# A change to a kernel

A Trainium2 kernel in Tile for eight cores. Each change is traced through the code before it is run; then its result is given, and at the end why.

## The inputs

From the reference program:

~~~python
kernel_name = 'mk_cond_resid_d2_seqx_r2_c85c95'
~~~

The reference program's inputs, by name, type and shape, before any split over the cores:

~~~text
x: bfloat16 [8, 512, 512]
cond_1024: bfloat16 [8, 512]
L0_cond_base_layer: bfloat16 [512, 512]
L0_cond_w1: bfloat16 [512, 512]
L0_cond_b1: bfloat16 [512]
L0_cond_w2: bfloat16 [512, 8192]
L0_cond_b2: bfloat16 [8192]
L0_cond_ln_g: bfloat16 [512]
L0_cond_ln_b: bfloat16 [512]
L1_cond_router_W: bfloat16 [1024, 8]
L1_cond_router_bias: bfloat16 [8]
L1_cond_w1: bfloat16 [512, 1024]
L1_cond_w3: bfloat16 [512, 1024]
L1_cond_w2: bfloat16 [1024, 512]
L1_cond_W1e: bfloat16 [8, 512, 512]
L1_cond_W2e: bfloat16 [8, 512, 512]
~~~

## The kernel

This version passes the check below.

~~~python
import concourse.bass as bass
from concourse import mybir
from concourse.libnrt import PhysicalAddress, get_dma_mask_from_physical, logical_to_physical_core_id
from concourse.masks import make_identity
from concourse.kernels.custom_comms.mesh import tile_mesh_einops_device
BF = mybir.dt.bfloat16
F32 = mybir.dt.float32
I32 = mybir.dt.int32
ACT = mybir.ActivationFunctionType
ALU = mybir.AluOpType
AX = mybir.AxisListType
ET = mybir.EngineType
ALL = ("core_a", "core_b", "hbm")
GROUPS = [list(range(8))]
P = 128
C = 512
NE = 8
SYNC = mybir.DependencyInfo(mybir.DependencyClass.Sync, mybir.DependencyReason.DATA)
NOSYNC = mybir.DependencyInfo(mybir.DependencyClass.NoSync, mybir.DependencyReason.DATA)
def input_shard_spec():
    return {
        "x": (ALL, None, None),
        "L0_cond_w1": (None, ALL),
        "L0_cond_b1": (ALL,),
        "L0_cond_w2": (None, ALL),
        "L0_cond_b2": (ALL,),
    }
def kernel(tc, ins, outs):
    from contextlib import ExitStack
    with ExitStack() as st:
        body(tc, ins, outs[0], st)
def body(tc, ins, out, st):
    from contextlib import ExitStack
    nc = tc.nc
    psum = bass.MemoryType.PSUM
    wp = st.enter_context(tc.tile_pool(name="w", bufs=1))
    kp = st.enter_context(tc.tile_pool(name="k", bufs=1))
    sp = st.enter_context(tc.tile_pool(name="s", bufs=2))
    psO = st.enter_context(tc.tile_pool(name="psO", bufs=2, space=psum))
    psT = st.enter_context(tc.tile_pool(name="psT", bufs=2, space=psum))
    psM = st.enter_context(tc.tile_pool(name="psM", bufs=1, space=psum))
    MM = [psM.tile([P, C], F32, name=f"mm{i}") for i in range(4)]
    early = ExitStack()
    ep = early.enter_context(tc.tile_pool(name="early", bufs=1))
    pid = nc.vector.partition_id()
    ordered = ExitStack()
    ordered.enter_context(tc.manual_schedule(engines={ET.PE, ET.DVE, ET.Activation, ET.SP}))
    cond = ep.tile([8, C], BF, name="cond")
    nc.sync.dma_start(cond[:], ins["cond_1024"][:, :])
    lng = ep.tile([P, 4], BF, name="lng")
    lnb = ep.tile([P, 4], BF, name="lnb")
    b1 = ep.tile([16, 4], BF, name="b1")
    b2 = ep.tile([P, 2, 4], BF, name="b2")
    rW = wp.tile([P, 8, NE], BF, name="rW")
    rb = kp.tile([P, NE], BF, name="rb")
    nc.scalar.dma_start(lng[:], ins["L0_cond_ln_g"][:].rearrange("(p k) -> p k", k=4))
    nc.scalar.dma_start(lnb[:], ins["L0_cond_ln_b"][:].rearrange("(p k) -> p k", k=4))
    nc.scalar.dma_start(b1[:], ins["L0_cond_b1"][:].rearrange("(p k) -> p k", k=4))
    nc.scalar.dma_start(b2[:], ins["L0_cond_b2"][:].rearrange("(n p t) -> p n t", n=2, t=4))
    x_tok = ep.tile([P, 4, C], BF, name="x_tok")
    nc.sync.dma_start(x_tok[:], ins["x"][0].rearrange("(a p) c -> p a c", p=P))
    w1c = ep.tile([P, 4, 64], BF, name="w1c")
    nc.sync.dma_start(w1c[:], ins["L0_cond_w1"][:, :].rearrange("(p k) i -> p k i", k=4))
    base = [ep.tile([P, 2, C], BF, name=f"base{n}") for n in range(2)]
    load_base = lambda n: nc.sync.dma_start(
        base[n][:], ins["L0_cond_base_layer"][n * 256 : (n + 1) * 256, :].rearrange("(a p) c -> p a c", p=P))
    load_base(0)
    w2c = [ep.tile([P, 4, C], BF, name=f"w2c{n}") for n in range(2)]
    def load_w2c(n, ks):
        return nc.sync.dma_start(w2c[n][:, ks], ins["L0_cond_w2"][:, n * C : (n + 1) * C].rearrange("(p k) i -> p k i", k=4)[:, ks])
    load_w2c(0, slice(0, 4))
    load_w2c(1, slice(0, 2))
    nc.scalar.dma_start(rb[:], ins["L1_cond_router_bias"][:].partition_broadcast(P))
    w1 = wp.tile([P, 2, 4, C], BF, name="w1")
    w3 = wp.tile([P, 2, 4, C], BF, name="w3")
    w2 = wp.tile([P, 8, C], BF, name="w2")
    W1e = [wp.tile([P, 2, 4, C], BF, name=f"W1e{i}") for i in range(4)]
    W2e = [wp.tile([P, 4, C], BF, name=f"W2e{e}") for e in range(NE)]
    def load_up(t, name, n):
        return nc.sync.dma_start(t[:, n], ins[name][:, n * C : (n + 1) * C].rearrange("(a p) e -> p a e", p=P))
    ident = kp.tile([P, P], BF, name="ident")
    make_identity(nc, ident[:])
    ones = kp.tile([P, P], BF, name="ones")
    nc.gpsimd.memset(ones[:], 1.0)
    mhalf = kp.tile([8, 1], F32, name="mhalf")
    nc.gpsimd.memset(mhalf[:], -0.5)
    tab = [kp.tile([8, 1], F32, name=f"tab{i}") for i in range(3)]
    nc.scalar.activation(tab[0][:], mhalf[:], ACT.Gelu)
    tri = kp.tile([P, P], BF, name="tri")
    nc.gpsimd.affine_select(out=tri[:], in_=ones[:], compare_op=ALU.is_gt, fill=0.0, base=0,
                            pattern=[[1, P]], channel_multiplier=-1)
    iow = kp.tile([P, NE], F32, name="iow")
    for e in range(NE):
        nc.gpsimd.memset(iow[:, e : e + 1], float(NE - e))
    ioti = ep.tile([P, C], I32, name="ioti")
    nc.gpsimd.iota(ioti[:], pattern=[[1, C]], base=-256, channel_multiplier=0)
    wz = kp.tile([P, C], BF, name="wz")
    nc.vector.memset(wz[:], 0.0)
    st6 = kp.tile([8, 6], F32, name="st6")
    nc.vector.bn_stats(st6[:], cond[:])
    mv = kp.tile([8, 2], F32, name="mv")
    nc.vector.bn_aggr(mv[:], st6[:])
    rstd = kp.tile([8, 1], F32, name="rstd")
    vareps = kp.tile([8, 1], F32, name="vareps")
    nc.vector.tensor_scalar(vareps[:], mv[:, 1:2], 1e-5, None, op0=ALU.add)
    nc.gpsimd.tensor_tensor(rstd[:], vareps[:], mhalf[:], op=ALU.pow)
    ident2 = kp.tile([P, P], BF, name="ident2")
    nc.vector.tensor_scalar(ident2[:], ident[:], 2.0, None, op0=ALU.mult)
    ln = ep.tile([8, C], BF, name="ln")
    nc.vector.tensor_scalar(ln[:], cond[:], mv[:, 0:1], rstd[:], op0=ALU.subtract, op1=ALU.mult)
    def keep_warm(n, scrap=None):
        scrap = scrap or psO.tile([P, C], F32, name="scrap", tag="o")
        for _ in range(n):
            nc.tensor.matmul(scrap[:], lhsT=wz[:, 0:P], rhs=wz[:], start=True, stop=True)
    scrap = psO.tile([P, C], F32, name="scrap", tag="o")
    keep_warm(8, scrap)
    nc.tensor.matmul(scrap[:, 0:256], lhsT=wz[:, 0:P], rhs=wz[:, 0:256], start=True, stop=True)
    pt = psT.tile([P, 4, 8], BF, name="pt", tag="t")
    for k in range(4):
        nc.tensor.transpose(pt[:, k, :], ln[:, k::4], ident[0:8, 0:8])
    aeg = kp.tile([P, 4, 8], F32, name="aeg")
    aeT = kp.tile([P, 4, 8], BF, name="aeT")
    nc.vector.tensor_tensor(aeg[:], pt[:], lng[:].unsqueeze(2).to_broadcast([P, 4, 8]), op=ALU.mult)
    nc.vector.tensor_tensor(aeT[:], aeg[:], lnb[:].unsqueeze(2).to_broadcast([P, 4, 8]), op=ALU.add)
    ptc = psO.tile([P, 4, 8], BF, name="ptc", tag="o")
    for k in range(4):
        nc.tensor.transpose(ptc[:, k, :], cond[:, k * P : (k + 1) * P], ident[0:8, 0:8])
    condT = kp.tile([P, 4, 8], BF, name="condT")
    nc.vector.tensor_copy(condT[:], ptc[:])
    xT = ep.tile([P, 4, C], BF, name="xT")
    hs = kp.tile([16, 4, 8], BF, name="hs")
    def add_identity(n):
        for k in range(2 * n, 2 * n + 2):
            blk = base[n][:, k % 2, k * P : (k + 1) * P]
            nc.vector.tensor_tensor(blk, blk, ident2[:], op=ALU.add)
    sent = []
    def hidden():
        ph = psO.tile([16, 4, 8], F32, name="ph", tag="o")
        for i in range(4):
            for k in range(4):
                nc.tensor.matmul(ph[:, i, :], lhsT=w1c[:, k, i::4], rhs=aeT[:, k, :], start=k == 0, stop=k == 3)
        hb = kp.tile([16, 4, 8], F32, name="hb")
        nc.vector.tensor_tensor(hb[:], ph[:], b1[:].unsqueeze(2).to_broadcast([16, 4, 8]), op=ALU.add)
        sent.append(nc.scalar.activation(hs[:], hb[:], ACT.Gelu))
    for k in range(4):
        if k == 2:
            add_identity(0)
            hidden()
        ptx = psT.tile([P, C], BF, name="ptx", tag="t")
        for a in range(4):
            nc.tensor.transpose(ptx[:, a * P : (a + 1) * P], x_tok[:, a, k * P : (k + 1) * P], ident[:])
        if k % 2:
            nc.scalar.copy(xT[:, k, :], ptx[:])
        else:
            nc.vector.tensor_copy(xT[:, k, :], ptx[:])
    hT = kp.tile([P, 4, 8], BF, name="hT")
    tile_mesh_einops_device(tc, hT[:].rearrange("p i b -> p (i b)"), hs[:].rearrange("p i b -> p (i b)"),
                            repeat="R q f -> S (R q) f", replica_groups=GROUPS, stream="hidden")
    held = load_w2c(1, slice(2, 4))
    tc.add_manual_dep(held.ins, sent[0].ins.name, SYNC, reason="behind the exchange of hT")
    load_base(1)
    nc.sync.dma_start(rW[:], ins["L1_cond_router_W"][:, :].rearrange("(a p) e -> p a e", p=P))
    load_up(w1, "L1_cond_w1", 0)
    iot = kp.tile([P, C], BF, name="iot")
    nc.gpsimd.tensor_copy(iot[:], ioti[:])
    iot0 = kp.tile([P, 256], BF, name="iot0")
    nc.gpsimd.tensor_scalar(iot0[:], ioti[:, 0:256], 256.0, None, op0=ALU.add)
    nc.scalar.activation(tab[1][:], mhalf[:], ACT.Sigmoid)
    px1 = [MM[j][:] for j in range(4)]
    def base_rows(k, js=range(4)):
        for j in js:
            nc.tensor.matmul(px1[j], lhsT=base[k // 2][:, k % 2, j * P : (j + 1) * P], rhs=xT[:, k, :], start=k == 0, stop=False)
    mine = ep.tile([8, 1024], BF, name="mine")
    condB = kp.tile([P, 4, P], BF, name="condB")
    nc.vector.tensor_copy(condB[:], condT[:, :, bass.ds(pid, 1)].to_broadcast([P, 4, P]))
    base_rows(0)
    base_rows(1, (0, 1))
    xb = [kp.tile([P, 4, 8], BF, name=f"xb{n}") for n in range(2)]
    def project(n):
        px = psT.tile([P, 4, 8], F32, name="px", tag="t")
        for t in range(4):
            for i in range(4):
                nc.tensor.matmul(px[:, t, :], lhsT=w2c[n][:, i, t::4], rhs=hT[:, i, :], start=i == 0, stop=i == 3)
        nc.vector.tensor_tensor(xb[n][:], px[:], b2[:, n, :].unsqueeze(2).to_broadcast([P, 4, 8]), op=ALU.add)
    def collect(n):
        pxt = psT.tile([8, 4, P], BF, name="pxt", tag="t")
        for t in range(4):
            nc.tensor.transpose(pxt[:, t, :], xb[n][:, t, :], ident[:])
        to = mine[:, n * C : (n + 1) * C].rearrange("b (p t) -> b t p", t=4)
        nc.vector.tensor_copy(to[:, :, 0:64], pxt[:, :, 0:64])
        return nc.scalar.copy(to[:, :, 64:P], pxt[:, :, 64:P])
    project(0)
    base_rows(1, (2, 3))
    collect(0)
    project(1)
    keep_warm(1)
    release = collect(1)
    add_identity(1)
    xw = ep.tile([8, 1024], BF, name="xw")
    tile_mesh_einops_device(tc, xw[:], mine[:], rearrange="R S c -> S R c", replica_groups=GROUPS)
    base_rows(2)
    pl = psT.tile([P, 4, NE], F32, name="pl", tag="t")
    for k in range(4):
        nc.tensor.matmul(pl[:], lhsT=condB[:, k, :], rhs=rW[:, 4 + k, :].unsqueeze(1).to_broadcast([P, 4, NE]), start=k == 0, stop=False)
    held = load_up(w3, "L1_cond_w3", 0)
    tc.add_manual_dep(held.ins, release.ins.name, SYNC, reason="behind the L0 exchange")
    load_up(w1, "L1_cond_w1", 1)
    load_up(w3, "L1_cond_w3", 1)
    pab = psT.tile([P, 8, 8], BF, name="pab", tag="t")
    for r in range(8):
        nc.tensor.transpose(pab[:, r, :], xw[:, r::8], ident[0:8, 0:8])
    ab = kp.tile([P, 8, 8], BF, name="ab")
    nc.vector.tensor_copy(ab[:], pab[:].rearrange("p r s -> p s r"))
    base_rows(3, (0,))
    uT = kp.tile([8, C], BF, name="uT")
    for n, eng in ((0, nc.scalar.copy), (1, nc.vector.tensor_copy)):
        pu = psO.tile([8, 256], F32, name="pu", tag="o")
        cols = slice(n * 256, (n + 1) * 256)
        for s in range(4):
            nc.tensor.matmul(pu[:], lhsT=ab[:, s, :], rhs=xT[:, s, cols], start=s == 0, stop=s == 3)
        eng(uT[:, cols], pu[:])
        if n == 0:
            pbT = psT.tile([8, 4, P], BF, name="pbT", tag="t")
            for s in range(4):
                nc.tensor.transpose(pbT[:, s, :], ab[:, 4 + s, :], ident[:])
            bT = kp.tile([8, 4, P], BF, name="bT")
            nc.scalar.copy(bT[:], pbT[:])
    base_rows(3, (1, 2, 3))
    x1T = kp.tile([P, 4, C], BF, name="x1T")
    for j in range(4):
        nc.tensor.matmul(px1[j], lhsT=bT[:, j, :], rhs=uT[:], start=False, stop=True)
    for j in range(4):
        if j % 2:
            nc.scalar.copy(x1T[:, j, :], px1[j])
        else:
            nc.vector.tensor_copy(x1T[:, j, :], px1[j])
    x1 = kp.tile([P, 4, 4, P], BF, name="x1")
    for k in (0, 2):
        nc.sync.dma_start_transpose(x1[:, k : k + 2].rearrange("p k a c -> p (k a) c"),
                                    x1T[:, k : k + 2, :].rearrange("p k t -> p (k t)"))
    for e in range(NE):
        nc.sync.dma_start(W1e[e // 2][:, e % 2], ins["L1_cond_W1e"][e].rearrange("(a p) h -> p a h", p=P))
        if e == 3:
            nc.sync.dma_start(w2[:], ins["L1_cond_w2"][:, :].rearrange("(a p) e -> p a e", p=P))
    def load_W2e(es):
        for e in es:
            nc.sync.dma_start(W2e[e][:], ins["L1_cond_W2e"][e].rearrange("(a p) h -> p a h", p=P))
    load_W2e(range(NE))
    def up_rows(acc, w, j, ks):
        n, c = divmod(j, 4)
        for k in ks:
            nc.tensor.matmul(acc[:], lhsT=w[:, n, k, c * P : (c + 1) * P], rhs=x1T[:, k, :], start=k == 0, stop=k == 3)
    for k in range(4):
        for a in range(4):
            nc.tensor.matmul(pl[:, a, :], lhsT=x1T[:, k, a * P : (a + 1) * P], rhs=rW[:, k, :], start=False, stop=a == 3 and k == 3)
        if k in (0, 1):
            up_rows(MM[0], w1, 0, (k,))
    sg = kp.tile([P, 4, NE], F32, name="sg")
    nc.scalar.activation(sg[:], pl[:], ACT.Sigmoid)
    g = kp.tile([P, 8, C], BF, name="g")
    def shared_up(j, between=None, after_all=None):
        pA, pB = MM[2 * (j % 2)], MM[2 * (j % 2) + 1]
        if j == 7:
            pB = psO.tile([P, C], F32, name="pB", tag="o")
        up_rows(pA, w1, j, range(4) if j else (2, 3))
        sA = sp.tile([P, C], BF, name="sA")
        nc.scalar.activation(sA[:], pA[:], ACT.Silu)
        if between:
            between()
        up_rows(pB, w3, j, range(4))
        if j < 4:
            sB = sp.tile([P, C], BF, name="sB")
            nc.scalar.copy(sB[:], pB[:])
            nc.gpsimd.tensor_tensor(g[:, j, :], sA[:], sB[:], op=ALU.mult)
        else:
            nc.vector.tensor_tensor(g[:, j, :], sA[:], pB[:], op=ALU.mult)
        if after_all:
            after_all()
    bc = lambda ap: ap.unsqueeze(2).to_broadcast([P, 4, NE])
    rb4 = rb[:].unsqueeze(1).to_broadcast([P, 4, NE])
    iow4 = iow[:].unsqueeze(1).to_broadcast([P, 4, NE])
    sel = kp.tile([P, 4, NE], F32, name="sel")
    nc.vector.tensor_tensor(sel[:], sg[:], rb4, op=ALU.add)
    mk2 = kp.tile([P, 2, 4, NE], F32, name="mk2")
    mcat = kp.tile([P, 4, 2, NE], BF, name="mcat")
    lt = kp.tile([P, 2, 4, NE], F32, name="lt")
    sv = [kp.tile([P, 4], F32, name=f"v{i}") for i in range(2)]
    sgm = [kp.tile([P, 4, NE], F32, name=f"sgm{i}") for i in range(2)]
    for i in range(2):
        m = kp.tile([P, 4], F32, name=f"m{i}")
        nc.vector.tensor_reduce(m[:], sel[:], axis=AX.X, op=ALU.max)
        eq = kp.tile([P, 4, NE], F32, name=f"eq{i}")
        nc.vector.tensor_tensor(eq[:], sel[:], bc(m[:]), op=ALU.is_equal)
        nc.vector.tensor_tensor(eq[:], eq[:], iow4, op=ALU.mult)
        nc.vector.tensor_reduce(m[:], eq[:], axis=AX.X, op=ALU.max)
        nc.vector.tensor_tensor(mk2[:, i], eq[:], bc(m[:]), op=ALU.is_equal)
        if i == 0:
            nc.vector.scalar_tensor_tensor(sel[:], mk2[:, 0], -1e30, sel[:], op0=ALU.mult, op1=ALU.add)
        nc.vector.tensor_tensor(lt[:, i], iow4, bc(m[:]), op=ALU.is_lt)
    nc.vector.tensor_tensor(mcat[:, :, 0, :], mk2[:, 0], mk2[:, 1], op=ALU.add)
    nc.vector.tensor_tensor(mcat[:, :, 1, :], lt[:, 0], lt[:, 1], op=ALU.add)
    shared_up(0)
    slots = []
    def positions():
        pp = psT.tile([P, 4, NE], F32, name="pp", tag="t")
        pc = psT.tile([1, 10, NE], F32, name="pc", tag="t")
        slots.extend((pp, pc))
        nc.tensor.matmul(pp[:], lhsT=tri[:], rhs=mcat[:, :, 0, :], start=True, stop=False)
        nc.tensor.matmul(pp[:], lhsT=ones[:], rhs=mcat[:, :, 1, :], start=False, stop=True)
        for a in range(4):
            nc.tensor.matmul(pc[:, a:4], lhsT=ones[:, 0:1], rhs=mcat[:, a : a + 1, 0].to_broadcast([P, 4 - a, NE]),
                             start=a == 0, stop=False)
        nc.tensor.matmul(pc[:, 4:8], lhsT=ones[:, 0:1], rhs=mcat[:, :, 1], start=False, stop=False)
        for i in range(2):
            nc.tensor.matmul(pc[:, 8:10], lhsT=ones[:, 0:1], rhs=mcat[:, i::2, 1], start=False, stop=i == 1)
    hslots = []
    def half_positions():
        pp = psT.tile([P, 4, NE], F32, name="pph", tag="t")
        hslots.append(pp)
        pairs = pp[:].rearrange("p (h a) e -> p h a e", a=2)
        nc.tensor.matmul(pp[:], lhsT=tri[:], rhs=mcat[:, :, 0, :], start=True, stop=False)
        nc.tensor.matmul(pairs[:, :, 1, :], lhsT=ones[:], rhs=mcat[:, 0::2, 0, :], start=False, stop=False)
        for i in range(2):
            nc.tensor.matmul(pairs, lhsT=ones[:], rhs=mcat[:, i::2, 1, :].unsqueeze(2).to_broadcast([P, 2, 2, NE]),
                             start=False, stop=i == 1)
    shared_up(1, None, positions)
    pp, pc = slots
    sm = kp.tile([P, 2, 4, NE], F32, name="sm")
    for i in range(2):
        nc.vector.tensor_tensor(sm[:, i], pp[:], mk2[:, i], op=ALU.mult)
    slot = kp.tile([P, 2, 4], F32, name="slot")
    nc.vector.tensor_reduce(slot[:], sm[:], axis=AX.X, op=ALU.add)
    Pm = []
    for a in range(4):
        u = sp.tile([P, 256], BF, name="u")
        nc.vector.tensor_scalar(u[:], iot0[:], slot[:, 0, a : a + 1], None, op0=ALU.is_equal)
        pm = kp.tile([P, 256], BF, name=f"Pm{a}")
        nc.vector.scalar_tensor_tensor(pm[:], iot0[:], slot[:, 1, a : a + 1], u[:], op0=ALU.is_equal, op1=ALU.add)
        Pm.append(pm)
    rowq = kp.tile([1, NE, 8], I32, name="rowq")
    nc.vector.tensor_copy(rowq[:], pc[:, 0:8].rearrange("p r e -> p e r"))
    row = kp.tile([1, 4, NE], I32, name="row")
    nc.vector.tensor_scalar(row[:, 0], pc[:, 3], 1.0, None, op0=ALU.max)
    nc.vector.tensor_copy(row[:, 1:3], pc[:, 8:10])
    nc.vector.tensor_copy(row[:, 3], pc[:, 1])
    for i in range(2):
        nc.vector.tensor_tensor(sgm[i][:], mk2[:, i], sg[:], op=ALU.mult)
        nc.vector.tensor_reduce(sv[i][:], sgm[i][:], axis=AX.X, op=ALU.add)
    den = kp.tile([P, 4], F32, name="den")
    ok = kp.tile([P, 4], F32, name="ok")
    rec = kp.tile([P, 4], F32, name="rec")
    nc.vector.tensor_tensor(den[:], sv[0][:], sv[1][:], op=ALU.add)
    nc.vector.tensor_scalar(ok[:], den[:], 1e-9, None, op0=ALU.is_gt)
    nc.vector.tensor_scalar(den[:], den[:], 1e-9, None, op0=ALU.add)
    nc.vector.reciprocal(rec[:], den[:])
    gs = [kp.tile([P, 4], F32, name=f"g{i}") for i in range(2)]
    for i in range(2):
        nc.vector.tensor_tensor(gs[i][:], sv[i][:], rec[:], op=ALU.mult)
        nc.vector.scalar_tensor_tensor(gs[i][:], gs[i][:], -0.5, ok[:], op0=ALU.add, op1=ALU.mult)
        nc.vector.tensor_scalar(gs[i][:], gs[i][:], 0.5, None, op0=ALU.add)
    early.close()
    lp = st.enter_context(tc.tile_pool(name="late", bufs=1, reuse_waits="tile"))
    why = "counts and exclusive prefix sums of 256 tokens' two choices by construction"
    flat = row[:].rearrange("p b e -> p (b e)")
    def registers(i, n, engines, lo, hi):
        return nc.values_load_multi_w_load_instructions(
            flat[:, i * NE : (i + n) * NE], engines=engines, min_val=lo, max_val=hi,
            skip_runtime_bounds_check_because=why)[1]
    msp, msa = {}, {}
    def set_shape(e):
        msp[e] = nc.tensor.move_shape([nc.tensor.shape_register(e)], [[(1, cnt[e])]])
        msa[e] = nc.scalar.move_shape([nc.scalar.shape_register(e)], [[(1, cnt[e])]])
    def after(inst, ms):
        tc.add_manual_dep(inst.ins, ms.ins.name, NOSYNC, reason="reads the shape register")
    xg = [lp.tile([P, 4, 384], BF, name=f"xg{a}") for a in range(4)]
    for a in range(4):
        nc.gpsimd.memset(xg[a][:, :, 256:384], 0.0)
    def dispatch(a, kk):
        pt2 = psT.tile([P, 2, 256], F32, name="pgat", tag="t")
        for k in range(2):
            nc.tensor.matmul(pt2[:, k, :], lhsT=x1[:, 2 * kk + k, a, :], rhs=Pm[a][:], start=True, stop=True)
        nc.scalar.copy(xg[a][:, 2 * kk : 2 * kk + 2, 0:256], pt2[:])
    xe, place = {}, {}
    def base_in_tile(e, a):
        return nc.s_assert_within(place[e][4 + a], min_val=0, max_val=256,
                                  skip_runtime_bounds_check_because=why)
    def locate(es):
        for e in es:
            place[e] = nc.values_load_multi_w_load_instructions(
                rowq[:, e, :], engines=(ET.DVE,), min_val=0, max_val=384, skip_runtime_bounds_check_because=why)[1]
    def fetch(es, tiles=range(4)):
        locate([e for e in es if e not in place])
        for a in tiles:
            for e in es:
                if e not in xe:
                    xe[e] = sp.tile([P, 4, C], BF, name="xe", bufs=6)
                to = xe[e][:, :, bass.ds(place[e][a - 1], P)] if a else xe[e][:, :, 0:P]
                nc.vector.tensor_copy(to, xg[a][:, :, bass.ds(base_in_tile(e, a), P)])
    step = lambda a, kk: (lambda: dispatch(a, kk))
    shared_up(2, None, step(0, 0))
    shared_up(3, step(0, 1), step(1, 0))
    shared_up(4, step(1, 1), step(2, 0))
    shared_up(5, step(2, 1), step(3, 0))
    cnt = registers(0, 1, (ET.PE, ET.Activation), 1, 512)
    set_shape(0)
    set_shape(1)
    fetch((0, 1), (0, 1))
    fetch((2, 3), (0, 1))
    shared_up(6, step(3, 1), half_positions)
    set_shape(2)
    set_shape(3)
    fetch((0, 1, 2, 3), (2,))
    locate((4, 5))
    fetch((0, 1), (3,))
    shared_up(7)
    nc.scalar.activation(tab[2][:], mhalf[:], ACT.Gelu)
    fetch((2, 3), (3,))
    fetch((4, 5))
    Pg = [kp.tile([P, 2, C], BF, name=f"Pg{h}") for h in range(2)]
    hslot = kp.tile([P, 2, 4], F32, name="hslot")
    smh = kp.tile([P, 2, 4, NE], F32, name="smh")
    for i in range(2):
        nc.vector.scalar_tensor_tensor(smh[:, i], hslots[0][:], -256.0, mk2[:, i], op0=ALU.add, op1=ALU.mult)
    nc.vector.tensor_reduce(hslot[:], smh[:], axis=AX.X, op=ALU.add)
    def gated(a, eng):
        u = [sp.tile([P, C], BF, name=f"u{i}{a // 2}", bufs=1) for i in range(2)]
        for i in range(2):
            eng.tensor_scalar(u[i][:], iot[:], hslot[:, i, a : a + 1], gs[i][:, a : a + 1], op0=ALU.is_equal, op1=ALU.mult)
        eng.tensor_tensor(Pg[a // 2][:, a % 2], u[0][:], u[1][:], op=ALU.add)
    gated(0, nc.gpsimd)
    gated(1, nc.gpsimd)
    he = [w1[:, 0], w1[:, 1], w3[:, 0], w3[:, 1]] + [lp.tile([P, 4, C], BF, name=f"he{e}")[:] for e in range(4, NE)]
    yT = [lp.tile([P, 4, 768], BF, name=f"yT{h}") for h in range(2)]
    GT = [kp.tile([P, 2, 4, P], BF, name=f"GT{h}") for h in range(2)]
    MM.extend(psT.tile([P, C], F32, name=f"mm{i}", tag="t") for i in (4, 5))
    for t in MM[4:]:
        nc.vector.memset(t[:, 0:256], 0.0)
    fence = kp.tile([P, 1], F32, name="fence")
    y = [x1T, kp.tile([P, 4, C], BF, name="y1")]
    o = [kp.tile([P, 2 if i < 2 else 1, 256], BF, name=f"o{i}") for i in range(6)]
    po = {}
    def bank(c, a):
        if (c, a) not in po:
            if c == 1 and a >= 2:
                po[c, a] = MM[a - 2][:, 0:256]
            elif c == 1:
                po[c, a] = psO.tile([P, 256], F32, name="po", tag="o")[:]
            else:
                t = psO.tile([P, 2, 256], F32, name="po", tag="o")
                po[c, a], po[c, a + 1] = t[:, 0, :], t[:, 1, :]
                po[c, a // 2, "both"] = t[:]
        return po[c, a]
    def mm1(e, js):
        rp, ra = nc.tensor.shape_register(e), nc.scalar.shape_register(e)
        for j in js:
            for k in range(4):
                after(nc.tensor.matmul(MM[j][:].shape_from_register(rp), lhsT=W1e[e // 2][:, e % 2, k, j * P : (j + 1) * P],
                                       rhs=xe[e][:, k, :].shape_from_register(rp), start=k == 0, stop=k == 3), msp[e])
            after(nc.scalar.activation(he[e][:, j, :].shape_from_register(ra),
                                       MM[j][:].shape_from_register(ra), ACT.Gelu), msa[e])
    def mm2(e, c):
        rp = nc.tensor.shape_register(e)
        for cc, eng in ((0, nc.scalar.copy), (1, nc.vector.tensor_copy)):
            ct = 2 * c + cc
            ps = MM[2 * (e % 2 if c else e % 3) + cc]
            for j in range(4):
                after(nc.tensor.matmul(ps[:].shape_from_register(rp), lhsT=W2e[e][:, j, ct * P : (ct + 1) * P],
                                       rhs=he[e][:, j, :].shape_from_register(rp), start=j == 0, stop=j == 3), msp[e])
            eng(yT[0][:, ct, bass.ds(bas0[e], 256)], ps[:, 0:256])
            eng(yT[1][:, ct, bass.ds(bas1[e], 256)], ps[:, bass.ds(cnt0[e], 256)])
    def down(c, units):
        for u in units:
            a, j = divmod(u, 8)
            nc.tensor.matmul(bank(c, a), lhsT=g[:, j, a * P : (a + 1) * P], rhs=w2[:, j, c * 256 : (c + 1) * 256],
                             start=j == 0 and (a % 2 == 0 or c == 1), stop=False)
    def y_rows(h, c, part):
        cols = slice(c * 256, (c + 1) * 256)
        pty = psT.tile([P, 2, 256], BF, name="pty", tag="t")
        for i in range(2):
            for cc in range(2):
                at = (2 * part + i) * P
                nc.tensor.transpose(pty[:, i, cc * P : (cc + 1) * P], yT[h][:, 2 * c + cc, at : at + P], ident[:])
        eng = nc.scalar.copy if part else nc.vector.tensor_copy
        eng(y[h][:, 2 * part : 2 * part + 2, cols], pty[:])
    def combine(c, tiles):
        cols = slice(c * 256, (c + 1) * 256)
        h = tiles[0] // 2
        for i in range(4):
            for a in tiles:
                nc.tensor.matmul(bank(c, a), lhsT=GT[h][:, a % 2, i, :], rhs=y[h][:, i, cols],
                                 start=False, stop=a == tiles[-1] and i == 3)
        for k in range(2):
            part = slice(k * P, (k + 1) * P)
            if len(tiles) == 2:
                to, acc, rows = o[h][:, :, part], po[c, h, "both"][:, :, part], x1[:, 2 * c + k, 2 * h : 2 * h + 2, :]
            else:
                blocks = lambda t: t.rearrange("p (k c) -> p k c", k=2)
                to, acc, rows = blocks(o[2 + tiles[0]][:, 0, :]), blocks(bank(c, tiles[0])), x1[:, 2 * c : 2 * c + 2, tiles[0], :]
            if k == 0 or len(tiles) == 2:
                nc.vector.scalar_tensor_tensor(to, acc, 1.0 / 3.0, rows, op0=ALU.mult, op1=ALU.add)
    def gate_rows(h):
        nc.sync.dma_start_transpose(GT[h][:].rearrange("p a i t -> p (a i) t"), Pg[h][:].rearrange("p a s -> p (a s)"))
    unit = iter(range(32))
    take = lambda n: [next(unit) for _ in range(n)]
    for e in range(NE):
        mm1(e, (0, 1))
        down(0, take((4, 2, 1, 1, 1, 1, 1, 1)[e]))
        if e + 4 < NE:
            set_shape(e + 4)
        mm1(e, (2,))
        down(0, take(1))
        mm1(e, (3,))
        if e == 1:
            fetch((6, 7))
            gated(2, nc.vector)
            gated(3, nc.vector)
            gate_rows(0)
            gate_rows(1)
        if e == 6:
            bas0 = registers(1, 1, (ET.DVE, ET.Activation), 0, 512)
            bas1 = registers(2, 1, (ET.DVE, ET.Activation), 0, 512)
            cnt0 = registers(3, 1, (ET.DVE, ET.Activation), 0, 256)
    for e in range(NE):
        mm2(e, 0)
        if e == 6:
            nc.vector.memset(fence[:], 0.0)
        down(0, take((4, 2, 1, 2, 1, 0, 0, 0)[e]))
    last = unit
    unit = iter(range(32))
    for e in range(NE):
        mm2(e, 1)
        if e in (1, 2):
            down(0, [next(last)])
            y_rows(0, 0, e - 1)
        elif e == 4:
            y_rows(1, 0, 0)
            y_rows(1, 0, 1)
        elif e in (3, 5):
            combine(0, (0, 1) if e == 3 else (2, 3))
        elif e >= 6:
            down(1, take(3))
    down(1, take(4))
    y_rows(0, 1, 0)
    y_rows(0, 1, 1)
    down(1, take(4))
    combine(1, (0,))
    down(1, take(2))
    combine(1, (1,))
    down(1, take(4))
    y_rows(1, 1, 0)
    y_rows(1, 1, 1)
    down(1, take(4))
    combine(1, (2,))
    down(1, take(8))
    combine(1, (3,))
    ordered.close()
    recv = [W1e[i][:].rearrange("p n k (r c) -> p (n k r) c", c=C) for i in range(4)]
    pieces = [(2 * h, 2, 0, recv[h], o[h][:]) for h in range(2)]
    for a in range(4):
        at = recv[2 + a // 2][:, :, a % 2 * 256 : a % 2 * 256 + 256]
        for rows in [slice(0, P)] if a in (1, 2) else [slice(0, 64), slice(64, P)]:
            pieces.append((a, rows, 256, at[rows], o[2 + a][rows]))
    with tc.collective(replica_groups=GROUPS, shared_outs=[*recv, fence[:]], sems=8) as tcc:
        for arm in tc.SwitchCoreId([ET.Pool, ET.SP], n=256):
            rank = arm.logical % 8
            first = arm.logical - rank
            phys = lambda r: logical_to_physical_core_id(first + r, arm.node_id_4, trn_type="TRN2")
            dst = phys(0)
            if rank:
                pa = PhysicalAddress.from_phys(dst, node_id=arm.node_id_4)
                mask = get_dma_mask_from_physical(arm.pa.phys, dst)
                for i, (_, _, _, to, mine) in enumerate(pieces):
                    tcc.remote_dma(to[:, rank, :], mine.rearrange("p a c -> p (a c)"), remote_sem=tcc.sems[i],
                                   pid=pa.pnc, routing_id=pa.rid, dma_engine_mask=mask)
            else:
                tcc.wait_entry_barrier(synchronizes=[*recv, fence[:]])
                total = sum(get_dma_mask_from_physical(phys(r), dst).bit_count() for r in range(1, 8))
                for h in range(2):
                    nc.gpsimd.dma_start(out[0, 2 * h * P : 2 * (h + 1) * P, 0:256].rearrange("(a p) c -> p a c", p=P), o[h][:])
                for a in range(4):
                    nc.gpsimd.dma_start(out[0, a * P : (a + 1) * P, 256:512], o[2 + a][:, 0, :])
                for i, (t, n, c, at, _) in enumerate(pieces):
                    tcc.wait_inc(tcc.sems[i], total, acquire=[at])
                    if i < 2:
                        for a in range(n):
                            nc.sync.dma_start(
                                out[1:8, (t + a) * P : (t + a + 1) * P, c : c + 256].rearrange("r p c -> p r c"),
                                at[:, 1:8, a * 256 : (a + 1) * 256])
                    else:
                        nc.sync.dma_start(
                            out[1:8, t * P + n.start : t * P + n.stop, c : c + 256].rearrange("r p c -> p r c"), at[:, 1:8, :])
~~~

## The check

Each version is built for the chip and then run in the instruction-level simulator with its race detector on. The run must end, and the outputs must be finite and agree with the reference within bounds. A version can fail by a data race, a semaphore race, a deadlock, NaN or inf, wrong values, a read of memory that it has not written, or a refusal by the build. The simulator fills memory that was never written with NaN and refuses most reads of bytes that still belong to an earlier tile. Tile gives a tile its slot at its first write; tiles of one tag take their slots in the order in which the code first writes them, while other ready work may be reordered; a deadlock over slots is found when the kernel is built. The race detector takes semaphore waits and drains, with what follows from them, as order. Queue order serves between TensorE's matmuls and transposes, except in the row-tile case below; on another engine it does not order a compute instruction's write after an earlier compute instruction's read, whatever the distance. It also counts as data races, when nothing orders them, two engines on one PSUM bank and 32-partition quadrant, reads included; two matmuls from different row tiles of one tiling mode into one bank and quadrant; and two Pool instructions in which different Q7 cores both read or both write the same 16 partitions, the cores being counted from each operand's start partition. A wait on an engine's compute instruction covers its earlier compute instructions. Most reads of SBUF or PSUM bytes last written under another tensor's name are refused, padding included.

## Change 1, to the kernel above

~~~diff
--- before.py
+++ after.py
@@ -480,7 +480,7 @@
             for cc in range(2):
                 at = (2 * part + i) * P
                 nc.tensor.transpose(pty[:, i, cc * P : (cc + 1) * P], yT[h][:, 2 * c + cc, at : at + P], ident[:])
-        eng = nc.scalar.copy if part else nc.vector.tensor_copy
+        eng = nc.scalar.copy if part or c == 0 else nc.vector.tensor_copy
         eng(y[h][:, 2 * part : 2 * part + 2, cols], pty[:])
     def combine(c, tiles):
         cols = slice(c * 256, (c + 1) * 256)
@@ -489,15 +489,16 @@
             for a in tiles:
                 nc.tensor.matmul(bank(c, a), lhsT=GT[h][:, a % 2, i, :], rhs=y[h][:, i, cols],
                                  start=False, stop=a == tiles[-1] and i == 3)
-        for k in range(2):
-            part = slice(k * P, (k + 1) * P)
-            if len(tiles) == 2:
-                to, acc, rows = o[h][:, :, part], po[c, h, "both"][:, :, part], x1[:, 2 * c + k, 2 * h : 2 * h + 2, :]
-            else:
-                blocks = lambda t: t.rearrange("p (k c) -> p k c", k=2)
-                to, acc, rows = blocks(o[2 + tiles[0]][:, 0, :]), blocks(bank(c, tiles[0])), x1[:, 2 * c : 2 * c + 2, tiles[0], :]
-            if k == 0 or len(tiles) == 2:
-                nc.vector.scalar_tensor_tensor(to, acc, 1.0 / 3.0, rows, op0=ALU.mult, op1=ALU.add)
+        if len(tiles) == 2:
+            third = sp.tile([P, 2, 256], F32, name="third")
+            nc.scalar.activation(third[:], po[c, h, "both"], ACT.Copy, scale=1.0 / 3.0)
+            for k in range(2):
+                part = slice(k * P, (k + 1) * P)
+                nc.gpsimd.tensor_tensor(o[h][:, :, part], third[:, :, part], x1[:, 2 * c + k, 2 * h : 2 * h + 2, :], op=ALU.add)
+        else:
+            blocks = lambda t: t.rearrange("p (k c) -> p k c", k=2)
+            nc.vector.scalar_tensor_tensor(blocks(o[2 + tiles[0]][:, 0, :]), blocks(bank(c, tiles[0])), 1.0 / 3.0,
+                                           x1[:, 2 * c : 2 * c + 2, tiles[0], :], op0=ALU.mult, op1=ALU.add)
     def gate_rows(h):
         nc.sync.dma_start_transpose(GT[h][:].rearrange("p a i t -> p (a i) t"), Pg[h][:].rearrange("p a s -> p (a s)"))
     unit = iter(range(32))
~~~

### Trace

1. The hunks in order.
 - `y_rows`: `eng` becomes `nc.scalar.copy` whenever `part or c == 0`. It alters who reads the PSUM tile `pty` (tag `t`) and writes `y[h]` for the calls (0,0,0) and (1,0,0).
 - `combine`, pair branch: a new F32 tile `third` [P, 2, 256] in pool `sp` (tag `third`, the pool's `bufs=2`), a ScalarE Copy scaled by 1/3 out of `po[c, h, "both"]`, and two Pool adds into `o[h]`.
 - `combine`, single branch: the k loop goes and one VectorE `scalar_tensor_tensor` remains, into `o[2 + tiles[0]]`.

2. `y_rows`. The trips with c = 0 are (0,0,0) at e = 1, (0,0,1) at e = 2, then (1,0,0) and (1,0,1) at e = 4. Each fills `pty` [P,2,256] BF, 1024 bytes in one bank, with four transposes, and one copy then moves it to `y[h][:, 2*part:2*part+2, 0:256]`. ScalarE may read PSUM and write SBUF. Could the moved copy lose an order that VectorE's queue gave? `y[0]` is `x1T`, last read by matmuls of `up_rows`. That is a TensorE read before a ScalarE write, which Tile tracks as WAR through the tile's access history. The two part copies write disjoint rows. `combine` reads `y[h]` on TensorE, a tracked RAW. With c = 1 the expression picks the same engine as before. Nothing is lost here.

3. Single branch. With c = 1 and tiles = (0,), the old loop at k = 0 issued one instruction over `blocks(...)`, [P,2,128], because of `if k == 0 or len(tiles) == 2`; k = 1 issued none. The new code issues that same instruction with the same `rows`, `x1[:, 2:4, a, :]`. Tiles (1,), (2,) and (3,) behave alike. Same arithmetic.

4. Pair branch, values. The calls are `combine(0, (0, 1))` at e = 3 and `combine(0, (2, 3))` at e = 5. `po[0, 0, "both"]` comes from `po[c, a // 2, "both"] = t[:]` with a = 0, and `po[0, 1, "both"]` with a = 2, so h = 0 and 1 both exist. Shapes are [P,2,256] into [P,2,256]. For k = 0 the add reads `third[:, :, 0:128]` and `x1[:, 0, 2h:2h+2, :]`, both [P,2,128]; for k = 1 it reads columns 128:256 and `x1[:, 1, ...]`. The old formula was acc/3 + x1, and the new one is the same, with an F32 intermediate. No value fault.

5. Operand legality. ScalarE reads F32 PSUM and writes SBUF. The Pool adds read `third` and `x1` and write `o[h]`, all SBUF, so the Trainium skill's PSUM page, which bars GpSimd from PSUM, is not offended. The mixed F32/BF16 add already has neighbours of its kind: `nc.gpsimd.tensor_scalar(iot0[:], ioti...)` converts on output.

6. Races and slots. Is each Pool add ordered behind the Copy? The producer is ScalarE on the tile `third`, a tracked RAW across engines. The two Pool adds write disjoint columns of `o[h]` at the same start partition 0, so each Q7 core stays on its own 16 partitions. `o[h]` is then read by `nc.gpsimd.dma_start(out...)` and by `tcc.remote_dma`; o[h] has one writer engine and the collective's reads are traced on the same tile. `third` is made twice with two slots, so no slot wait arises.

7. PSUM release. `psO` has two slots, used by `po` for (0,0) and (0,2), then for (1,0) and (1,1). `down(1, take(3))` at e = 6 covers units 0-2, a = 0, and needs the slot of the h = 0 tile. That tile's last reader is now the ScalarE Copy at e = 3, issued before ScalarE's e = 4 work. Slot (1,1) follows the Copy at e = 5. Both Copies wait on TensorE work issued earlier, so no cycle forms.

8. Space: `third` takes 2*256*4 = 2048 bytes per partition, two slots, 4096 bytes. Does it fit? Summed per partition.
 - `w`: rW 128, w1, w3, w2 24576, W1e 4*8192 = 32768, W2e 8*4096 = 32768. Total 90240.
 - `late`: xg 4*3072 = 12288, he 4*4096 = 16384, yT 2*6144 = 12288. Total 40960. `early` (x_tok 4096, xT 4096, base 4096, w2c 8192, mine and xw 4096, ioti 2048, cond and ln 2048, w1c 512, small 128) is 29312, under `late`, which takes its place.
 - `s` before: sA 2048, sB 2048, u 1024, xe 6*4096 = 24576, u00, u10, u01, u11 4096. Total 33792; with `third` 37888.

9. Pool `k`, each tile padded to 32 bytes.
 - Large: g 8192, x1T 4096, x1 4096, y1 4096, Pg 4096, GT 4096, o 2*1024 + 4*512 = 4096, Pm 2048. Sum 34816.
 - Middle: wz, iot, condB, uT, bT 5120; iot0 512; ident, ones, tri, ident2 1024. Sum 6656.
 - Routing: sg 128, sel 128, mk2 256, mcat 128, lt 256, sgm 256, eq 256, sm 256, smh 256, rowq 256, row 128. Sum 2304.
 - Conditioning: aeg 128, aeT 64, condT 64, hs 64, hb 128, hT 64, xb 128, ab 128. Sum 768.
 - Small at 32 each: rb, mhalf, three tab, iow, st6, mv, rstd, vareps, two v, two m, slot, den, ok, rec, g0, g1, hslot, fence. That is 22 tiles, 704.
 - Total 45248.

10. Sum before: 90240 + 45248 + 33792 + 40960 = 210240. Sum after: 214336. The Trainium skill's SBUF page gives 224 KiB active less 16 KiB of descriptor scratch, about 208 KiB, 212992 bytes. The earlier version fits with 2752 bytes left; the changed one exceeds by 1344. Could padding account for it? Without padding the small tiles shrink by under 600 bytes, which still leaves an excess. Could `third` share a slot? Its tag is new in `sp`, and `sp` stays open from the start beside `w`, `k` and `late`. `early` is already replaced by `late`. Any staging tile inside `tile_mesh_einops_device`, not printed, could only add.

11. Weighing. The data flow, orders, PSUM slots and values all close. What remains is the byte total, certain on every schedule and met when the build places the pools. The forecast is a refusal for lack of SBUF space; the doubt is the exact size of the reserve, which is stated as approximate.

Verdict before the run: the build refuses it (chance of passing: 23 in 100).

### Result

The version was refused by the build.

~~~text
ValueError: Not enough space for pool "late" with 40 kb per partition, max_allocated=0 in MemoryType.SB. There was 38.53125 kb per partition left
Pool allocated at kernel.py:423
~~~

## Trying a fix

Step 10 found it. Pool "late" needs 40 kb and 38.53125 kb is left: short by 1504 bytes, against step 10's 1344. `third` holds 4096 bytes in two slots; with one slot 2048 come back, and its F32 intermediate stays.

~~~diff
--- before.py
+++ after.py
@@ -491,5 +491,5 @@
                                  start=False, stop=a == tiles[-1] and i == 3)
         if len(tiles) == 2:
-            third = sp.tile([P, 2, 256], F32, name="third")
+            third = sp.tile([P, 2, 256], F32, name="third", bufs=1)
             nc.scalar.activation(third[:], po[c, h, "both"], ACT.Copy, scale=1.0 / 3.0)
             for k in range(2):
~~~

With one slot 40.53125 kb is left for the 40 kb, a margin of 544 bytes. The Copy at e = 5 now waits for the two Pool adds of e = 3. Those need only the first Copy and `x1`, so no cycle of slots forms. The remaining risk is a hidden allocation above 544 bytes after "late", or a fault in the moved work that the refusal hid; both look small. Chance of passing: 88 in 100.

The patched version passed the check.

The pass confirms that one slot for `third` leaves room for pool "late", and that the wait it adds closes no cycle; the patched version was not run on a chip. The patch cures the fault. It gives up the overlap of the second Copy with the first pair of Pool adds, which two slots allowed. The moved copy and the Pool adds ran only together, so no hunk is proven alone.

## Why change 1 failed

The rule that decides is that a tag reserves its largest tile's bytes times the `bufs` in force, however few of its tiles are live at once. The code gives `bufs=2` for pool `s`, and the message gives the space left for "late". Before the change the tag `third` did not exist, so its 4096 bytes were free and "late" fitted with 2592 bytes to spare.

On a chip. The build refuses this version, so no program exists and nothing reaches a chip.

The trace in hindsight. Steps 8 to 10 decided it: 4096 added bytes against a small reserve, though they do not name `late` as the pool that is refused. Step 10 is off in two numbers. "2752 bytes left" is 2592, and "exceeds by 1344" is 1504. Its pool sums recount correctly; the missing 160 bytes lie between the skill page's approximate 208 KiB and what the message leaves, and the printed code does not show their owner. Step 5's "already has neighbours of its kind" is weak support: the quoted `iot0` line takes one I32 tensor and adds 256.0, while no earlier Pool add mixes F32 and BF16 tensors. The patched version passes with that add, the moved copies and the PSUM reads in it, so the check accepts them together. Step 10's remark on staging rested on unprinted code.

To carry over. When a change adds a tile under a new tag to a pool that is still open when a later pool is placed, multiply its bytes by the `bufs` in force, the tile's own or else the pool's, and compare with the space that the later pool has to spare, allowing for a few hundred bytes that the printed tiles do not explain.
